# A change to a kernel

A Trainium2 kernel in Tile for eight cores. Each change is traced through the code before it is run; then its result is given, and at the end why.

## The inputs

From the reference program:

~~~python
kernel_name = 'mk_recurrent_d1_jaxref_r4_2a51d3'
~~~

The reference program's inputs, by name, type and shape, before any split over the cores:

~~~text
L0_attn_x: bfloat16 [8, 512, 512]
L0_attn_Wq: bfloat16 [512, 256]
L0_attn_Wk: bfloat16 [512, 256]
L0_attn_Wkg1: bfloat16 [512, 16]
L0_attn_Wkg2: bfloat16 [16, 256]
L0_attn_bkg2: bfloat16 [256]
L0_attn_Wv: bfloat16 [512, 512]
L0_attn_Wg: bfloat16 [512, 512]
L0_attn_bg: bfloat16 [512]
L0_attn_Wo: bfloat16 [512, 512]
L0_attn_ln1_w: bfloat16 [512]
L0_attn_ln2_w: bfloat16 [512]
L0_attn_W1: bfloat16 [512, 1408]
L0_attn_W3: bfloat16 [512, 1408]
L0_attn_W2: bfloat16 [1408, 512]
L0_ffn_U: bfloat16 [8, 512, 64]
L0_ffn_V: bfloat16 [8, 64, 512]
L0_ffn_W1: bfloat16 [512, 512]
L0_ffn_b1: bfloat16 [512]
L0_ffn_W2: bfloat16 [512, 8]
L0_ffn_b2: bfloat16 [8]
~~~

## The kernel

This version passes the check below.

~~~python
import math
import concourse.bass as bass
import concourse.tile as tile
from concourse import mybir
from concourse.replica_groups import get_cc_xor_peer_info
BF = mybir.dt.bfloat16
F32 = mybir.dt.float32
ACT = mybir.ActivationFunctionType
ALU = mybir.AluOpType
AX = mybir.AxisListType
EPS = 1e-5
ET = mybir.EngineType
def input_shard_spec():
    return {"L0_attn_x": (("core_a", "core_b", "hbm"), None, None)}
def kernel(tc, ins, outs):
    nc = tc.nc
    ins = {k: v[tuple(slice(None) for _ in v.shape)] for k, v in ins.items()}
    out = outs[0]
    x = ins["L0_attn_x"]
    pe, act, dve, pool, sp = nc.tensor, nc.scalar, nc.vector, nc.gpsimd, nc.sync
    with (
        tc.tile_pool(name="sb", bufs=1) as sb,
        tc.tile_pool(name="rot", bufs=2) as rot,
        tc.tile_pool(name="ps", bufs=1, space=bass.MemoryType.PSUM) as ps,
    ):
        nxt = {"a": 0, "b": 0}
        def bank(i, shape, dt=F32, name="pb"):
            return ps.tile(shape, dt, name=name, tag="bank%d" % i)
        def psa(shape, dt=F32, name="pa"):
            nxt["a"] += 1
            return bank((nxt["a"] - 1) % 4, shape, dt, name)
        def psb(shape, dt=F32, name="pb"):
            nxt["b"] += 1
            return bank(4 + (nxt["b"] - 1) % 4, shape, dt, name)
        eng = {ET.PE, ET.Activation, ET.DVE, ET.Pool, ET.SP}
        with tc.manual_schedule(engines=eng):
            emit(tc, nc, sb, rot, psa, psb, bank, nxt, ins, out)
def emit(tc, nc, sb, rot, psa, psb, bank, nxt, ins, out):
    pe, act, dve, pool, sp = nc.tensor, nc.scalar, nc.vector, nc.gpsimd, nc.sync
    x = ins["L0_attn_x"]
    act.preload_act_table_set("natural_log_exp_and_others")
    xs = sb.tile([128, 4, 512], BF, name="xs")
    xr = x[0].rearrange("(a p) d -> a p d", p=128)
    for a, e in enumerate((sp, act, sp, act)):
        e.dma_start(out=xs[:, a, :], in_=xr[a])
    def wload(eng, key, k, n):
        t = sb.tile([128, k, n], BF, name="w_" + key)
        eng.dma_start(out=t[:], in_=ins[key].rearrange("(k p) n -> p k n", p=128))
        return t
    pvb = sb.tile([128, 18], BF, name="pvb")
    off = {}
    o = 0
    for key, k in (("L0_attn_ln1_w", 4), ("L0_attn_bkg2", 2), ("L0_ffn_b1", 4), ("L0_attn_bg", 4), ("L0_attn_ln2_w", 4)):
        off[key] = o
        o += k
    def load_vec(eng, key, k):
        eng.dma_start(out=pvb[:, off[key]:off[key] + k], in_=ins[key].rearrange("(k p) -> p k", p=128))
    def pvec(key, i, n=1):
        return pvb[:, off[key] + i:off[key] + i + n]
    wkg1 = wload(sp, "L0_attn_Wkg1", 4, 16)
    wkg2 = sb.tile([16, 256], BF, name="wkg2")
    sp.dma_start(out=wkg2[:], in_=ins["L0_attn_Wkg2"])
    vn = sb.tile([128, 4, 512], BF, name="vn", tag="tO")
    sp.dma_start(out=vn[:], in_=ins["L0_ffn_V"].rearrange("(a b) r d -> (b r) a d", b=2))
    wk = wload(sp, "L0_attn_Wk", 4, 256)
    wq = wload(sp, "L0_attn_Wq", 4, 256)
    wv = wload(sp, "L0_attn_Wv", 4, 512)
    load_vec(sp, "L0_ffn_b1", 4)
    b2b = sb.tile([128, 8], BF, name="b2b")
    sp.dma_start(out=b2b[:], in_=ins["L0_ffn_b2"].partition_broadcast(128))
    load_vec(sp, "L0_attn_bg", 4)
    load_vec(sp, "L0_attn_ln2_w", 4)
    wf1 = wload(sp, "L0_ffn_W1", 4, 512)
    wf2 = wload(sp, "L0_ffn_W2", 4, 8)
    wg = wload(sp, "L0_attn_Wg", 4, 512)
    un = sb.tile([128, 8, 4, 64], BF, name="un", tag="tS")
    sp.dma_start(out=un[:], in_=ins["L0_ffn_U"].rearrange("k (p a) r -> p k a r", a=4))
    wo = wload(sp, "L0_attn_Wo", 4, 512)
    w1 = wload(sp, "L0_attn_W1", 4, 1408)
    w3 = wload(sp, "L0_attn_W3", 4, 1408)
    w2 = wload(sp, "L0_attn_W2", 11, 512)
    warm = sb.tile([128, 512], BF, name="warm")
    nc.vector.memset(warm[:], 0.0)
    def const(shape, name, dt=BF):
        return sb.tile(shape, dt, name=name)
    cbias = const([128, 5], "cbias", F32)
    for i, val in enumerate((EPS, EPS * EPS, 1.0, math.log(32 ** -0.5), 0.0)):
        pool.memset(cbias[:, i:i + 1], val)
    ident = const([128, 128], "ident")
    pool.memset(ident[:], 0.0)
    pool.affine_select(out=ident[:], in_=ident[:], compare_op=ALU.not_equal, fill=1.0, base=0,
                       pattern=[[-1, 128]], channel_multiplier=1)
    load_vec(pool, "L0_attn_ln1_w", 4)
    load_vec(pool, "L0_attn_bkg2", 2)
    lnw = const([128, 8], "lnw", F32)
    pool.tensor_copy(out=lnw[:, 0:4], in_=pvec("L0_attn_ln1_w", 0, 4))
    def band(t, val, nb, step, width):
        pool.memset(t, val)
        pool.affine_select(out=t, in_=t, compare_op=ALU.is_ge, fill=0.0, base=0,
                           pattern=[[-step, nb], [0, width]], channel_multiplier=1)
        pool.affine_select(out=t, in_=t, compare_op=ALU.is_ge, fill=0.0, base=step - 1,
                           pattern=[[step, nb], [0, width]], channel_multiplier=-1)
    bk16 = const([128, 8, 32], "bk16")
    band(bk16[:], 1.0, 8, 16, 32)
    tmask = const([128, 2, 128], "tmask")
    for hh in range(2):
        pool.tensor_copy(out=tmask[0:64, hh, :], in_=bk16[0:64, 0:4, :].rearrange("p a b -> p (a b)"))
        pool.tensor_copy(out=tmask[64:128, hh, :], in_=bk16[64:128, 4:8, :].rearrange("p a b -> p (a b)"))
    pmask = const([128, 2], "pmask", F32)
    pm4 = const([128, 4, 2], "pm4", F32)
    pool.tensor_copy(out=pm4[:], in_=bk16[:, :, 0].rearrange("p (a b) -> p a b", b=2))
    pool.tensor_tensor(out=pm4[:, 0:2], in0=pm4[:, 0:2], in1=pm4[:, 2:4], op=ALU.add)
    pool.tensor_tensor(out=pmask[:], in0=pm4[:, 0], in1=pm4[:, 1], op=ALU.add)
    cau = const([128, 128], "cau")
    pool.memset(cau[:], 1.0)
    pool.affine_select(out=cau[:], in_=cau[:], compare_op=ALU.is_ge, fill=0.0, base=0,
                       pattern=[[1, 128]], channel_multiplier=-1)
    causal = const([128, 64], "causal")
    pool.tensor_copy(out=causal[0:64, :], in_=cau[0:64, 0:64])
    pool.tensor_copy(out=causal[64:128, :], in_=cau[64:128, 64:128])
    wsum = sb.tile([128, 4, 16, 16], F32, name="wsum", tag="tA")
    wvv = wv[:].rearrange("p k (h d) -> p k h d", d=32)
    pool.tensor_tensor(out=wsum[:], in0=wvv[:, :, :, 0:16], in1=wvv[:, :, :, 16:32], op=ALU.add)
    for n in (8, 4, 2, 1):
        pool.tensor_tensor(out=wsum[:, :, :, 0:n], in0=wsum[:, :, :, 0:n], in1=wsum[:, :, :, n:2 * n], op=ALU.add)
    pool.tensor_scalar(out=wsum[:, :, :, 0:1], in0=wsum[:, :, :, 0:1], scalar1=1.0 / 32, scalar2=None, op0=ALU.mult)
    for k in range(4):
        pool.tensor_tensor(out=wvv[:, k], in0=wvv[:, k], in1=wsum[:, k, :, 0:1].to_broadcast([128, 16, 32]), op=ALU.subtract)
    nhalf = const([128, 4], "nhalf", F32)
    pool.memset(nhalf[:], -0.5)
    pool.tensor_copy(out=lnw[:, 4:8], in_=pvec("L0_attn_ln2_w", 0, 4))
    bd32 = const([128, 4, 32], "bd32")
    band(bd32[:], 1.0 / 32.0, 4, 32, 32)
    jsel = const([128, 4, 16], "jsel")
    pool.memset(jsel[:], 0.0)
    for g in range(4):
        pool.tensor_copy(out=jsel[:, g, 4 * g:4 * g + 4], in_=bd32[:, :, 0])
    rsel = const([16, 4, 128], "rsel")
    band(rsel[:].rearrange("p g (a b) -> p (g a) b", b=32), 1.0, 16, 1, 32)
    sel8 = const([8, 4, 128], "sel8")
    band(sel8[:].rearrange("p g (a b) -> p (g a) b", b=64), 1.0, 8, 1, 64)
    recv = sb.tile([128, 7, 2048], BF, name="recv")
    fin = sb.tile([128, 4, 512], BF, name="fin", tag="tM")
    units = [(0, 0, 512), (1, 0, 512), (2, 0, 512), (3, 0, 256), (3, 256, 256)]
    with tc.collective(replica_groups=[list(range(8))], shared_outs=[recv[:]], sems=len(units)) as cc:
        compute(locals())
        recv4 = recv[:].rearrange("p r (a d) -> p r a d", a=4)
        for arm in tc.SwitchCoreId([ET.Pool, ET.SP], n=128):
            rank = arm.logical % 8
            if rank == 0:
                cc.wait_entry_barrier(synchronizes=[recv[:]])
            for u, (a, c0, cn) in enumerate(units):
                cs = slice(c0, c0 + cn)
                if rank:
                    info = get_cc_xor_peer_info(arm.logical, rank)
                    cc.remote_dma(recv4[:, rank - 1, a, cs], fin[:, a, cs], remote_sem=cc.sems[u],
                                  pid=info.peer_pid, routing_id=info.peer_routing_id, dma_engine_mask=info.peer_dma_mask)
                else:
                    inc = sum(bin(get_cc_xor_peer_info(arm.logical ^ r, r).peer_dma_mask).count("1") for r in range(1, 8))
                    sp.dma_start(out=out[0, a * 128:a * 128 + 128, cs], in_=fin[:, a, cs])
                    cc.wait_inc(cc.sems[u], inc, acquire=[recv4[:, :, a, cs]])
                    sp.dma_start(out=out[1:8, a * 128:a * 128 + 128, cs].rearrange("r p d -> p r d"), in_=recv4[:, :, a, cs])
def compute(env):
    warm = env["warm"]
    (nc, tc, sb, rot, psa, psb, bank, pvec, units, fin) = (env[k] for k in "nc tc sb rot psa psb bank pvec units fin".split())
    (xs, wkg1, wkg2, wk, wq, wv, wf1, wf2, wg, vn, un, wo, w1, w3, w2) = (
        env[k] for k in "xs wkg1 wkg2 wk wq wv wf1 wf2 wg vn un wo w1 w3 w2".split())
    (cbias, ident, tmask, pmask, causal, b2b, nhalf, jsel, rsel, sel8, lnw) = (
        env[k] for k in "cbias ident tmask pmask causal b2b nhalf jsel rsel sel8 lnw".split())
    pe, act, dve, pool, sp = nc.tensor, nc.scalar, nc.vector, nc.gpsimd, nc.sync
    def proj(p, w, m, src):
        for k in range(4):
            pe.matmul(p[:], lhsT=w[:, k, m * 128:m * 128 + 128], rhs=src[:, k, :], start=k == 0, stop=k == 3)
        return p
    vT = sb.tile([128, 4, 512], BF, name="vT")
    uT = sb.tile([128, 4, 512], BF, name="uT", tag="tD")
    def vT_tr(d):
        p = psa([128, 512], BF, "ptv")
        for a in range(4):
            pe.transpose(p[:, a * 128:a * 128 + 128], vn[:, a, d * 128:d * 128 + 128], ident[:])
        return p
    xn = sb.tile([128, 4, 512], BF, name="xn")
    hn = sb.tile([128, 4, 512], BF, name="hn", tag="tH")
    xnT = sb.tile([128, 4, 512], BF, name="xnT")
    hT = sb.tile([128, 4, 512], BF, name="hT")
    mv = sb.tile([128, 4, 2], F32, name="mv")
    rr = sb.tile([128, 4, 2], F32, name="rr")
    st = sb.tile([128, 4, 6], F32, name="st")
    def ln_stats(half):
        for a in (2 * half, 2 * half + 1):
            dve.bn_stats(out=st[:, a, :], in_=xs[:, a, :])
            dve.bn_aggr(out=mv[:, a, :], in_=st[:, a, :])
        s = slice(2 * half, 2 * half + 2)
        act.activation(out=rr[:, s, 0], in_=mv[:, s, 1], func=ACT.Ln, bias=cbias[:, 0:1], scale=1.0)
        act.activation(out=rr[:, s, 1], in_=mv[:, s, 1], func=ACT.Ln, bias=cbias[:, 1:2], scale=1.0 + EPS)
        act.activation(out=rr[:, s, :], in_=rr[:, s, :], func=ACT.Exp, scale=-0.5)
    def normed(dst, a, i):
        dve.tensor_scalar(out=dst[:, a, :], in0=xs[:, a, :], scalar1=mv[:, a, 0:1], scalar2=rr[:, a, i:i + 1],
                          op0=ALU.subtract, op1=ALU.mult)
    def tr_half(src, half, name):
        pt = psb([128, 4, 256], BF, name)
        for b in range(2):
            for k in range(4):
                pe.transpose(pt[:, k, b * 128:b * 128 + 128], src[:, 2 * half + b, k * 128:k * 128 + 128], ident[:])
        return pt
    HS = [slice(0, 256), slice(256, 512)]
    wrm = bank(7, [128, 512], F32, "wrm")
    for _ in range(11):
        pe.matmul(wrm[:], lhsT=warm[:, 0:128], rhs=warm[:], start=True, stop=True)
    pv_ = [vT_tr(0), vT_tr(1)]
    ln_stats(0)
    ln_stats(1)
    act.copy(out=vT[:, 0, :], in_=pv_[0][:])
    act.copy(out=vT[:, 1, :], in_=pv_[1][:])
    for a in range(4):
        normed(hn, a, 1)
    pt = tr_half(hn, 0, "pth")
    for k in range(4):
        act.activation(out=hT[:, k, HS[0]], in_=pt[:, k, :], func=ACT.Copy, scale=lnw[:, k:k + 1])
    pv_ = [vT_tr(2), vT_tr(3)]
    pt = tr_half(hn, 1, "pth")
    for k in range(4):
        dve.tensor_scalar(out=hT[:, k, HS[1]], in0=pt[:, k, :], scalar1=lnw[:, k:k + 1], scalar2=None, op0=ALU.mult)
    act.copy(out=vT[:, 2, :], in_=pv_[0][:])
    act.copy(out=vT[:, 3, :], in_=pv_[1][:])
    g1 = psb([16, 512], F32, "g1")
    for k in range(4):
        pe.matmul(g1[:], lhsT=wkg1[:, k, :], rhs=hT[:, k, :], start=k == 0, stop=k == 3)
    g1s = sb.tile([16, 512], BF, name="g1s")
    act.copy(out=g1s[:], in_=g1[:])
    for a in range(4):
        normed(xn, a, 0)
    pk = [proj(psa([128, 512], F32, "pk0"), wk, 0, hT), None]
    az = sb.tile([128, 2, 512], F32, name="az", tag="tZ")
    mz = sb.tile([128, 2, 512], F32, name="mz", tag="tM")
    G = sb.tile([128, 2, 512], F32, name="G", tag="tG")
    D = sb.tile([128, 2, 512], F32, name="D", tag="tD")
    Gv = G[:].rearrange("p h (c t) -> p h c t", t=64)
    Dv = D[:].rearrange("p h (c t) -> p h c t", t=64)
    eq = sb.tile([128, 2, 512], BF, name="eq")
    ek = sb.tile([128, 2, 512], BF, name="ek")
    dc = sb.tile([128, 2, 7], F32, name="dc")
    zs = []
    for hh in range(2):
        z = psb([128, 512], F32, "z")
        pe.matmul(z[:], lhsT=wkg2[:, hh * 128:hh * 128 + 128], rhs=g1s[:], start=True, stop=True)
        zs.append(z)
    for hh in range(2):
        bz = pvec("L0_attn_bkg2", hh)
        act.activation(out=az[:, hh, :], in_=zs[hh][:], func=ACT.Abs, bias=bz, scale=1.0)
        act.activation(out=az[:, hh, :], in_=az[:, hh, :], func=ACT.Exp, scale=-1.0)
        act.activation(out=az[:, hh, :], in_=az[:, hh, :], func=ACT.Ln, bias=cbias[:, 2:3], scale=1.0)
    def m_z(hh):
        dve.tensor_scalar(out=mz[:, hh, :], in0=zs[hh][:], scalar1=pvec("L0_attn_bkg2", hh), scalar2=0.0, op0=ALU.add, op1=ALU.min)
    m_z(0)
    pt = tr_half(xn, 0, "ptx")
    dve.tensor_copy(out=xnT[:, :, HS[0]], in_=pt[:])
    m_z(1)
    pk[1] = proj(psa([128, 512], F32, "pk1"), wk, 1, hT)
    pt = tr_half(xn, 1, "ptx")
    pq = [proj(psa([128, 512], F32, "pq"), wq, hh, hT) for hh in range(2)]
    for hh in range(2):
        dve.tensor_tensor_scan(out=G[:, hh, :], data0=mz[:, hh, :], data1=az[:, hh, :], initial=0.0,
                               op0=ALU.add, op1=ALU.subtract)
        if hh == 0:
            dve.tensor_copy(out=xnT[:, :, HS[1]], in_=pt[:])
        dve.tensor_tensor(out=Dv[:, hh], in0=Gv[:, hh], in1=Gv[:, hh, :, 31:32].to_broadcast([128, 8, 64]), op=ALU.subtract)
        dve.tensor_scalar(out=D[:, hh, :], in0=D[:, hh, :], scalar1=640.0, scalar2=-640.0, op0=ALU.min, op1=ALU.max)
    dve.tensor_tensor(out=dc[:], in0=Gv[:, :, 1:8, 31], in1=Gv[:, :, 0:7, 31], op=ALU.subtract)
    hf = sb.tile([128, 4, 512], BF, name="hf")
    pf = []
    def ffn_mm(m):
        pf.append(proj(psb([128, 512], F32, "pf"), wf1, m, xnT))
    def ffn_act(m):
        act.activation(out=hf[:, m, :], in_=pf[m][:], func=ACT.Relu, bias=pvec("L0_ffn_b1", m), scale=1.0)
    def e_k(hh):
        act.activation(out=ek[:, hh, :], in_=D[:, hh, :], func=ACT.Exp, scale=-1.0 / 16, bias=cbias[:, 3:4])
    def e_q(hh):
        act.activation(out=eq[:, hh, :], in_=D[:, hh, :], func=ACT.Exp, scale=1.0 / 16)
    kt = sb.tile([128, 2, 512], BF, name="kt")
    qt = sb.tile([128, 2, 512], BF, name="qt")
    qm = sb.tile([128, 2, 2, 512], BF, name="qm")
    v = sb.tile([128, 4, 512], BF, name="v")
    def qm0(hh):
        dve.tensor_scalar(out=qm[:, hh, 0, :], in0=qt[:, hh, :], scalar1=pmask[:, 0:1], scalar2=None, op0=ALU.mult)
    def qm1(hh):
        act.activation(out=qm[:, hh, 1, :], in_=qt[:, hh, :], func=ACT.Copy, scale=pmask[:, 1:2])
    def v_mm(a):
        p = psb([128, 512], F32, "pv")
        for k in range(4):
            pe.matmul(p[:], lhsT=hT[:, k, a * 128:a * 128 + 128], rhs=wv[:, k, :], start=k == 0, stop=k == 3)
        return p
    def v_ev(a, p):
        act.copy(out=v[:, a, :], in_=p[:])
    for m in range(4):
        ffn_mm(m)
    e_k(0)
    e_q(0)
    ffn_act(0)
    e_k(1)
    e_q(1)
    act.activation(out=dc[:], in_=dc[:], func=ACT.Exp, scale=1.0 / 16)
    for hh in range(2):
        dve.tensor_tensor(out=kt[:, hh, :], in0=pk[hh][:], in1=ek[:, hh, :], op=ALU.mult)
        dve.tensor_tensor(out=qt[:, hh, :], in0=pq[hh][:], in1=eq[:, hh, :], op=ALU.mult)
        qm0(hh)
    ffn_act(1)
    ffn_act(2)
    qm1(0)
    qm1(1)
    ffn_act(3)
    A = sb.tile([128, 2, 4, 8, 64], BF, name="A", tag="tA")
    T = sb.tile([128, 8, 2, 128], BF, name="T")
    def scores(half):
        banks = [bank(i, [128, 8, 64], F32, "psc") for i in range(4)]
        for al in range(2):
            a = 2 * half + al
            for hh in range(2):
                for par in range(2):
                    slot = al * 4 + hh * 2 + par
                    for e in range(2):
                        tsl = slice(a * 128 + e * 64, a * 128 + e * 64 + 64)
                        for rg in range(4):
                            r = slice(32 * rg, 32 * rg + 32)
                            pe.matmul(banks[rg][64 * e:64 * e + 64, slot, :], lhsT=kt[r, hh, tsl], rhs=qm[r, hh, par, tsl],
                                      start=True, stop=True, tile_position=(32 * rg, 64 * e))
        return banks
    def A_evac(half, rg, banks):
        dve.tensor_tensor(out=A[:, half, rg], in0=banks[rg][:],
                          in1=causal[:].unsqueeze(1).to_broadcast([128, 8, 64]), op=ALU.mult)
    ktk = sb.tile([128, 4, 256], BF, name="ktk")
    p0 = v_mm(0)
    v_ev(0, p0)
    p1 = v_mm(1)
    v_ev(1, p1)
    pt = bank(6, [128, 4, 256], BF, "ptk")
    for a in range(4):
        for hh in range(2):
            pe.transpose(pt[:, a, hh * 128:hh * 128 + 128], kt[:, hh, a * 128:a * 128 + 128], ident[:])
    dve.tensor_copy(out=ktk[:], in_=pt[:])
    banks = scores(0)
    env["nxt"]["b"] = 3
    p2 = v_mm(2)
    v_ev(2, p2)
    p3 = v_mm(3)
    v_ev(3, p3)
    for rg in range(4):
        A_evac(0, rg, banks)
    lg = bank(5, [128, 4, 8], F32, "plg")
    for a in range(4):
        for m in range(4):
            pe.matmul(lg[:, a, :], lhsT=hf[:, m, a * 128:a * 128 + 128], rhs=wf2[:, m, :], start=m == 0, stop=m == 3)
    lgs = sb.tile([128, 4, 8], F32, name="lgs")
    sm = sb.tile([128, 4, 1], F32, name="sm")
    al_ = sb.tile([128, 4, 8], BF, name="al_")
    dve.tensor_tensor(out=lgs[:], in0=lg[:], in1=b2b[:].unsqueeze(1).to_broadcast([128, 4, 8]), op=ALU.add)
    dve.tensor_reduce(out=sm[:, :, 0], in_=lgs[:], axis=AX.X, op=ALU.max)
    dve.tensor_tensor(out=lgs[:], in0=lgs[:], in1=sm[:].to_broadcast([128, 4, 8]), op=ALU.subtract)
    act.activation(out=lgs[:], in_=lgs[:], func=ACT.Exp)
    act.preload_act_table_set("silu_and_others")
    ups = [[None, None], [None, None]]
    for ah in range(2):
        for e in range(2):
            ups[e][ah] = bank((6, 4, 7, 5)[2 * ah + e], [128, 2, 2, 128], F32, "pu")
            for al in range(2):
                a = 2 * ah + al
                if 2 * a + e == 7:
                    continue
                for hh in range(2):
                    for j in range(2):
                        g = 2 * hh + j
                        pe.matmul(ups[e][ah][64 * j:64 * j + 64, al, hh, :],
                                  lhsT=ktk[64 * e:64 * e + 64, a, g * 64:g * 64 + 64],
                                  rhs=v[64 * e:64 * e + 64, a, g * 128:g * 128 + 128], start=True, stop=True)
    def U(c):
        return ups[c % 2][c // 4][:, (c // 2) % 2]
    def chain_X(c, P):
        X = rot.tile([128, 2, 128], F32, name="X")
        dve.tensor_tensor(out=X[:], in0=P, in1=dc[:, :, c:c + 1].to_broadcast([128, 2, 128]), op=ALU.mult)
        pool.tensor_tensor(out=T[:, c + 1], in0=X[:], in1=tmask[:], op=ALU.mult)
        return X
    def chain_P(c, X):
        P = rot.tile([128, 2, 128], F32, name="P")
        dve.tensor_tensor(out=P[:], in0=X[:], in1=U(c + 1), op=ALU.add)
        return P[:]
    soft = [lambda: dve.tensor_reduce(out=sm[:, :, 0], in_=lgs[:], axis=AX.X, op=ALU.add),
            lambda: dve.reciprocal(out=sm[:], in_=sm[:]),
            lambda: dve.tensor_tensor(out=al_[:], in0=lgs[:], in1=sm[:].to_broadcast([128, 4, 8]), op=ALU.mult)]
    banks = scores(1)
    Pc = U(0)
    for c in range(7):
        X = chain_X(c, Pc)
        if soft:
            soft.pop(0)()
        if 1 <= c <= 4:
            A_evac(1, c - 1, banks)
        if c < 6:
            Pc = chain_P(c, X)
    env["nxt"]["a"] = 0
    sg = sb.tile([128, 4, 512], BF, name="sg", tag="tG")
    for g in range(4):
        p = proj(psa([128, 512], F32, "pg"), wg, g, hT)
        act.activation(out=sg[:, g, :], in_=p[:], func=ACT.Silu, bias=pvec("L0_attn_bg", g), scale=1.0)
    act.preload_act_table_set("natural_log_exp_and_others")
    pat = bank(6, [8, 512], BF, "pat")
    for a in range(4):
        pe.transpose(pat[:, a * 128:a * 128 + 128], al_[:, a, :], ident[:])
    alT = sb.tile([8, 512], BF, name="alT")
    act.copy(out=alT[:], in_=pat[:])
    for q in range(4):
        p = bank((4, 6, 7, 5)[q], [128, 4, 128], BF, "ptu")
        for a in range(4):
            for kk in range(2):
                pe.transpose(p[64 * kk:64 * kk + 64, a, :], un[:, 2 * q + kk, a, :], ident[:])
        act.copy(out=uT[:, q, :].rearrange("p (j a) -> p a j", a=4), in_=p[:])
    vxs = sb.tile([128, 4, 512], BF, name="vxs", tag="tH")
    env["nxt"]["b"] = 0
    def vx(q):
        pab = psb([128, 512], F32, "pab")
        pe.matmul(pab[:], lhsT=sel8[:, q, :], rhs=alT[:], start=True, stop=True)
        ab = rot.tile([128, 512], BF, name="ab")
        act.copy(out=ab[:], in_=pab[:])
        p = proj(psb([128, 512], F32, "pvx"), vT, q, xnT)
        dve.tensor_tensor(out=vxs[:, q, :], in0=p[:], in1=ab[:], op=ALU.mult)
    vx(0)
    ob = [[bank(2 * e + j, [128, 2, 4, 64], F32, "po") for j in range(2)] for e in range(2)]
    for a in range(4):
        for e in range(2):
            c = 2 * a + e
            if c == 0:
                continue
            for hh in range(2):
                for j in range(2):
                    first = hh == 0 and c in (1, 2)
                    pe.matmul(ob[e][j][:, hh, a, :], lhsT=T[64 * j:64 * j + 64, c, hh, :],
                              rhs=qt[64 * j:64 * j + 64, hh, c * 64:c * 64 + 64],
                              start=first, stop=False, skip_group_check=True)
    for a in range(4):
        for rg in range(4):
            for hh in range(2):
                for par in range(2):
                    head = hh * 8 + rg * 2 + par
                    jg = head % 4
                    pair = (head // 4) % 2
                    slot = (a % 2) * 4 + hh * 2 + par
                    for e in range(2):
                        pe.matmul(ob[e][pair][32 * jg:32 * jg + 32, hh, a, :],
                                  lhsT=v[64 * e:64 * e + 64, a, head * 32:head * 32 + 32],
                                  rhs=A[64 * e:64 * e + 64, a // 2, rg, slot, :],
                                  start=False, stop=True, skip_group_check=True, tile_position=(64 * e, 32 * jg))
    sq = sb.tile([128, 4, 512], BF, name="sq", tag="tS")
    w = sb.tile([128, 4, 512], BF, name="w", tag="tO")
    def perm(t, e, j):
        return t[:].rearrange("p (h j) (a e t) -> p j e h a t", j=2, e=2, t=64)[:, j, e]
    for e in range(2):
        for j in range(2):
            act.activation(out=perm(sq, e, j), in_=ob[e][j][:], func=ACT.Square)
            dve.tensor_tensor(out=perm(w, e, j), in0=ob[e][j][:], in1=perm(sg, e, j), op=ALU.mult)
    vx(1)
    vx(2)
    env["nxt"]["a"] = 0
    pvar = psa([16, 512], F32, "pvar")
    for g in range(4):
        pe.matmul(pvar[:], lhsT=jsel[:, g, :], rhs=sq[:, g, :], start=g == 0, stop=g == 3)
    lnv = sb.tile([16, 512], F32, name="lnv")
    rstd = sb.tile([16, 512], BF, name="rstd")
    act.activation(out=lnv[:], in_=pvar[:], func=ACT.Ln, bias=cbias[0:16, 0:1], scale=1.0)
    act.activation(out=rstd[:], in_=lnv[:], func=ACT.Exp, scale=-0.5)
    vx(3)
    act.preload_act_table_set("silu_and_others")
    gff = sb.tile([128, 4, 512], BF, name="gff", tag="tG")
    ccx = sb.tile([128, 4, 512], F32, name="ccx", tag="tA")
    x1 = sb.tile([128, 4, 512], F32, name="x1")
    xn2 = sb.tile([128, 4, 512], BF, name="xn2", tag="tO")
    h2T = sb.tile([128, 4, 512], BF, name="h2T", tag="tS")
    ms = sb.tile([128, 4], F32, name="ms")
    r2 = sb.tile([128, 4], F32, name="r2")
    def u_mm(a):
        p = psb([128, 512], F32, "puo")
        for q in range(4):
            pe.matmul(p[:], lhsT=vxs[:, q, a * 128:a * 128 + 128], rhs=uT[:, q, :], start=q == 0, stop=q == 3)
        return p
    def u_act(a, p):
        act.activation(out=gff[:, a, :], in_=p[:], func=ACT.Silu)
    def wo_out(a):
        p = psb([128, 512], F32, "pwo")
        for g in range(4):
            pe.matmul(p[:], lhsT=og[:, g, a * 128:a * 128 + 128], rhs=wo[:, g, :], start=g == 0, stop=g == 3)
        dve.tensor_tensor(out=x1[:, a, :], in0=p[:], in1=xn[:, a, :], op=ALU.add)
        junk = rot.tile([128, 512], BF, name="junk")
        act.activation(out=junk[:], in_=x1[:, a, :], func=ACT.Square, scale=512 ** -0.5, accum_out=ms[:, a:a + 1])
    def ln2(a):
        dve.tensor_scalar(out=ms[:, a:a + 1], in0=ms[:, a:a + 1], scalar1=EPS, scalar2=None, op0=ALU.add)
        pool.tensor_tensor(out=r2[:, a:a + 1], in0=ms[:, a:a + 1], in1=nhalf[:, 0:1], op=ALU.pow)
    def ln2_apply(a):
        dve.tensor_scalar(out=xn2[:, a, :], in0=x1[:, a, :], scalar1=r2[:, a:a + 1], scalar2=None, op0=ALU.mult)
    def h2_half(half):
        pt = tr_half(xn2, half, "pt2")
        for k in range(4):
            if half == 0 and k % 2:
                act.activation(out=h2T[:, k, HS[half]], in_=pt[:, k, :], func=ACT.Copy, scale=lnw[:, 4 + k:5 + k])
            else:
                dve.tensor_scalar(out=h2T[:, k, HS[half]], in0=pt[:, k, :], scalar1=lnw[:, 4 + k:5 + k], scalar2=None, op0=ALU.mult)
    og = sb.tile([128, 4, 512], BF, name="og", tag="tZ")
    for g in range(4):
        p = psa([128, 512], F32, "prb")
        pe.matmul(p[:], lhsT=rsel[:, g, :], rhs=rstd[:], start=True, stop=True)
        dve.tensor_tensor(out=og[:, g, :], in0=p[:], in1=w[:, g, :], op=ALU.mult)
    u_act(0, u_mm(0))
    u_act(1, u_mm(1))
    wo_out(0)
    wo_out(1)
    ln2(0)
    ln2(1)
    ln2_apply(0)
    ln2_apply(1)
    wo_out(2)
    wo_out(3)
    u_act(2, u_mm(2))
    h2_half(0)
    u_act(3, u_mm(3))
    ln2(2)
    ln2(3)
    ln2_apply(2)
    ln2_apply(3)
    for a in range(4):
        pool.tensor_tensor(out=ccx[:, a, :], in0=x1[:, a, :], in1=gff[:, a, :], op=ALU.mult)
        pool.tensor_tensor(out=ccx[:, a, :], in0=ccx[:, a, :], in1=xs[:, a, :], op=ALU.add)
    hm = sb.tile([128, 11, 512], BF, name="hm")
    def up(t0, n, per):
        ts = slice(t0, t0 + n)
        for m0 in range(0, 11, per):
            if t0 == 0 and m0 == 2:
                h2_half(1)
            nm = min(per, 11 - m0)
            p = psa([128, 2, per, n], F32, "pw13")
            for i, wt in enumerate((w1, w3)):
                for mi in range(nm):
                    m = m0 + mi
                    for k in range(4):
                        pe.matmul(p[:, i, mi, :], lhsT=wt[:, k, m * 128:m * 128 + 128], rhs=h2T[:, k, ts], start=k == 0, stop=k == 3)
            s1 = rot.tile([128, 2, 128] if per == 2 else [128, 1, 256], BF, name="s1")
            act.activation(out=s1[:, 0:nm], in_=p[:, 0, 0:nm], func=ACT.Silu)
            dve.tensor_tensor(out=hm[:, m0:m0 + nm, ts], in0=p[:, 1, 0:nm], in1=s1[:, 0:nm], op=ALU.mult)
    def down(u):
        a, c0, cn = units[u]
        cs = slice(c0, c0 + cn)
        p = psb([128, 512], F32, "pw2")
        for m in range(11):
            pe.matmul(p[:, 0:cn], lhsT=hm[:, m, a * 128:a * 128 + 128], rhs=w2[:, m, cs], start=m == 0, stop=m == 10)
        y = rot.tile([128, 512], F32, name="y")
        dve.tensor_tensor(out=y[:, 0:cn], in0=p[:, 0:cn], in1=gff[:, a, cs], op=ALU.mult)
        dve.tensor_tensor(out=fin[:, a, cs], in0=y[:, 0:cn], in1=ccx[:, a, cs], op=ALU.add)
    up(0, 256, 1)
    down(0)
    down(1)
    up(256, 128, 2)
    down(2)
    up(384, 128, 2)
    down(3)
    down(4)
~~~

## The check

Each version is built for the chip and then run in the instruction-level simulator with its race detector on. The run must end, and the outputs must be finite and agree with the reference within bounds. A version can fail by a data race, a semaphore race, a deadlock, NaN or inf, wrong values, a read of memory that it has not written, or a refusal by the build. The simulator fills memory that was never written with NaN and refuses most reads of bytes that still belong to an earlier tile. Tile gives a tile its slot at its first write; tiles of one tag take their slots in the order in which the code first writes them, while other ready work may be reordered; a deadlock over slots is found when the kernel is built. The race detector takes semaphore waits and drains, with what follows from them, as order. Queue order serves between TensorE's matmuls and transposes, except in the row-tile case below; on another engine it does not order a compute instruction's write after an earlier compute instruction's read, whatever the distance. It also counts as data races, when nothing orders them, two engines on one PSUM bank and 32-partition quadrant, reads included; two matmuls from different row tiles of one tiling mode into one bank and quadrant; and two Pool instructions in which different Q7 cores both read or both write the same 16 partitions, the cores being counted from each operand's start partition. A wait on an engine's compute instruction covers its earlier compute instructions. Most reads of SBUF or PSUM bytes last written under another tensor's name are refused, padding included.

## Change 1, to the kernel above

~~~diff
--- before.py
+++ after.py
@@ -210,27 +210,25 @@
     pv_ = [vT_tr(0), vT_tr(1)]
     ln_stats(0)
     ln_stats(1)
-    act.copy(out=vT[:, 0, :], in_=pv_[0][:])
-    act.copy(out=vT[:, 1, :], in_=pv_[1][:])
     for a in range(4):
         normed(hn, a, 1)
     pt = tr_half(hn, 0, "pth")
     for k in range(4):
         act.activation(out=hT[:, k, HS[0]], in_=pt[:, k, :], func=ACT.Copy, scale=lnw[:, k:k + 1])
-    pv_ = [vT_tr(2), vT_tr(3)]
+    pv_ += [vT_tr(2), vT_tr(3)]
     pt = tr_half(hn, 1, "pth")
     for k in range(4):
         dve.tensor_scalar(out=hT[:, k, HS[1]], in0=pt[:, k, :], scalar1=lnw[:, k:k + 1], scalar2=None, op0=ALU.mult)
-    act.copy(out=vT[:, 2, :], in_=pv_[0][:])
-    act.copy(out=vT[:, 3, :], in_=pv_[1][:])
+    act.copy(out=vT[:, 0, :], in_=pv_[0][:])
     g1 = psb([16, 512], F32, "g1")
     for k in range(4):
         pe.matmul(g1[:], lhsT=wkg1[:, k, :], rhs=hT[:, k, :], start=k == 0, stop=k == 3)
     g1s = sb.tile([16, 512], BF, name="g1s")
     act.copy(out=g1s[:], in_=g1[:])
+    for d in range(1, 4):
+        act.copy(out=vT[:, d, :], in_=pv_[d][:])
     for a in range(4):
         normed(xn, a, 0)
-    pk = [proj(psa([128, 512], F32, "pk0"), wk, 0, hT), None]
     az = sb.tile([128, 2, 512], F32, name="az", tag="tZ")
     mz = sb.tile([128, 2, 512], F32, name="mz", tag="tM")
     G = sb.tile([128, 2, 512], F32, name="G", tag="tG")
@@ -240,30 +238,33 @@
     eq = sb.tile([128, 2, 512], BF, name="eq")
     ek = sb.tile([128, 2, 512], BF, name="ek")
     dc = sb.tile([128, 2, 7], F32, name="dc")
+    px = tr_half(xn, 0, "ptx")
     zs = []
     for hh in range(2):
         z = psb([128, 512], F32, "z")
         pe.matmul(z[:], lhsT=wkg2[:, hh * 128:hh * 128 + 128], rhs=g1s[:], start=True, stop=True)
         zs.append(z)
-    for hh in range(2):
-        bz = pvec("L0_attn_bkg2", hh)
-        act.activation(out=az[:, hh, :], in_=zs[hh][:], func=ACT.Abs, bias=bz, scale=1.0)
+    def abs_z(hh):
+        act.activation(out=az[:, hh, :], in_=zs[hh][:], func=ACT.Abs, bias=pvec("L0_attn_bkg2", hh), scale=1.0)
+    def log_z(hh):
         act.activation(out=az[:, hh, :], in_=az[:, hh, :], func=ACT.Exp, scale=-1.0)
         act.activation(out=az[:, hh, :], in_=az[:, hh, :], func=ACT.Ln, bias=cbias[:, 2:3], scale=1.0)
     def m_z(hh):
         dve.tensor_scalar(out=mz[:, hh, :], in0=zs[hh][:], scalar1=pvec("L0_attn_bkg2", hh), scalar2=0.0, op0=ALU.add, op1=ALU.min)
+    dve.tensor_copy(out=xnT[:, :, HS[0]], in_=px[:])
+    abs_z(0)
+    m_z(1)
+    log_z(0)
     m_z(0)
-    pt = tr_half(xn, 0, "ptx")
-    dve.tensor_copy(out=xnT[:, :, HS[0]], in_=pt[:])
-    m_z(1)
-    pk[1] = proj(psa([128, 512], F32, "pk1"), wk, 1, hT)
-    pt = tr_half(xn, 1, "ptx")
+    abs_z(1)
+    log_z(1)
+    px = tr_half(xn, 1, "ptx")
+    dve.tensor_copy(out=xnT[:, :, HS[1]], in_=px[:])
+    pk = [proj(psa([128, 512], F32, "pk"), wk, hh, hT) for hh in range(2)]
     pq = [proj(psa([128, 512], F32, "pq"), wq, hh, hT) for hh in range(2)]
     for hh in range(2):
         dve.tensor_tensor_scan(out=G[:, hh, :], data0=mz[:, hh, :], data1=az[:, hh, :], initial=0.0,
                                op0=ALU.add, op1=ALU.subtract)
-        if hh == 0:
-            dve.tensor_copy(out=xnT[:, :, HS[1]], in_=pt[:])
         dve.tensor_tensor(out=Dv[:, hh], in0=Gv[:, hh], in1=Gv[:, hh, :, 31:32].to_broadcast([128, 8, 64]), op=ALU.subtract)
         dve.tensor_scalar(out=D[:, hh, :], in0=D[:, hh, :], scalar1=640.0, scalar2=-640.0, op0=ALU.min, op1=ALU.max)
     dve.tensor_tensor(out=dc[:], in0=Gv[:, :, 1:8, 31], in1=Gv[:, :, 0:7, 31], op=ALU.subtract)
@@ -302,6 +303,7 @@
     act.activation(out=dc[:], in_=dc[:], func=ACT.Exp, scale=1.0 / 16)
     for hh in range(2):
         dve.tensor_tensor(out=kt[:, hh, :], in0=pk[hh][:], in1=ek[:, hh, :], op=ALU.mult)
+    for hh in range(2):
         dve.tensor_tensor(out=qt[:, hh, :], in0=pq[hh][:], in1=eq[:, hh, :], op=ALU.mult)
         qm0(hh)
     ffn_act(1)
@@ -329,24 +331,19 @@
         dve.tensor_tensor(out=A[:, half, rg], in0=banks[rg][:],
                           in1=causal[:].unsqueeze(1).to_broadcast([128, 8, 64]), op=ALU.mult)
     ktk = sb.tile([128, 4, 256], BF, name="ktk")
-    p0 = v_mm(0)
-    v_ev(0, p0)
-    p1 = v_mm(1)
-    v_ev(1, p1)
-    pt = bank(6, [128, 4, 256], BF, "ptk")
+    pvs = [v_mm(0)]
+    pt = psb([128, 4, 256], BF, "ptk")
     for a in range(4):
         for hh in range(2):
             pe.transpose(pt[:, a, hh * 128:hh * 128 + 128], kt[:, hh, a * 128:a * 128 + 128], ident[:])
     dve.tensor_copy(out=ktk[:], in_=pt[:])
+    v_ev(0, pvs[0])
     banks = scores(0)
-    env["nxt"]["b"] = 3
-    p2 = v_mm(2)
-    v_ev(2, p2)
-    p3 = v_mm(3)
-    v_ev(3, p3)
+    for a in range(1, 4):
+        v_ev(a, v_mm(a))
     for rg in range(4):
         A_evac(0, rg, banks)
-    lg = bank(5, [128, 4, 8], F32, "plg")
+    lg = psb([128, 4, 8], F32, "plg")
     for a in range(4):
         for m in range(4):
             pe.matmul(lg[:, a, :], lhsT=hf[:, m, a * 128:a * 128 + 128], rhs=wf2[:, m, :], start=m == 0, stop=m == 3)
@@ -361,7 +358,7 @@
     ups = [[None, None], [None, None]]
     for ah in range(2):
         for e in range(2):
-            ups[e][ah] = bank((6, 4, 7, 5)[2 * ah + e], [128, 2, 2, 128], F32, "pu")
+            ups[e][ah] = psb([128, 2, 2, 128], F32, "pu")
             for al in range(2):
                 a = 2 * ah + al
                 if 2 * a + e == 7:
@@ -374,47 +371,47 @@
                                   rhs=v[64 * e:64 * e + 64, a, g * 128:g * 128 + 128], start=True, stop=True)
     def U(c):
         return ups[c % 2][c // 4][:, (c // 2) % 2]
-    def chain_X(c, P):
-        X = rot.tile([128, 2, 128], F32, name="X")
-        dve.tensor_tensor(out=X[:], in0=P, in1=dc[:, :, c:c + 1].to_broadcast([128, 2, 128]), op=ALU.mult)
-        pool.tensor_tensor(out=T[:, c + 1], in0=X[:], in1=tmask[:], op=ALU.mult)
-        return X
-    def chain_P(c, X):
-        P = rot.tile([128, 2, 128], F32, name="P")
-        dve.tensor_tensor(out=P[:], in0=X[:], in1=U(c + 1), op=ALU.add)
-        return P[:]
+    P = [sb.tile([128, 2, 128], F32, name="P%d" % i) for i in range(3)]
+    def chain_T(c):
+        for hh in range(2):
+            pool.scalar_tensor_tensor(out=T[:, c + 1, hh], in0=P[c % 3][:, hh], scalar=dc[:, hh, c:c + 1], in1=tmask[:, hh],
+                                      op0=ALU.mult, op1=ALU.mult)
+    def chain_P(c):
+        for hh in range(2):
+            dve.scalar_tensor_tensor(out=P[(c + 1) % 3][:, hh], in0=P[c % 3][:, hh], scalar=dc[:, hh, c:c + 1], in1=U(c + 1)[:, hh],
+                                     op0=ALU.mult, op1=ALU.add)
     soft = [lambda: dve.tensor_reduce(out=sm[:, :, 0], in_=lgs[:], axis=AX.X, op=ALU.add),
             lambda: dve.reciprocal(out=sm[:], in_=sm[:]),
             lambda: dve.tensor_tensor(out=al_[:], in0=lgs[:], in1=sm[:].to_broadcast([128, 4, 8]), op=ALU.mult)]
     banks = scores(1)
-    Pc = U(0)
+    dve.tensor_copy(out=P[0][:], in_=U(0))
     for c in range(7):
-        X = chain_X(c, Pc)
+        chain_T(c)
+        if c < 6:
+            chain_P(c)
         if soft:
             soft.pop(0)()
-        if 1 <= c <= 4:
-            A_evac(1, c - 1, banks)
-        if c < 6:
-            Pc = chain_P(c, X)
+        if c <= 3:
+            A_evac(1, c, banks)
     env["nxt"]["a"] = 0
     sg = sb.tile([128, 4, 512], BF, name="sg", tag="tG")
     for g in range(4):
         p = proj(psa([128, 512], F32, "pg"), wg, g, hT)
         act.activation(out=sg[:, g, :], in_=p[:], func=ACT.Silu, bias=pvec("L0_attn_bg", g), scale=1.0)
-    act.preload_act_table_set("natural_log_exp_and_others")
-    pat = bank(6, [8, 512], BF, "pat")
+    env["nxt"]["b"] = env["nxt"]["b"] % 4
+    pat = psb([8, 512], BF, "pat")
     for a in range(4):
         pe.transpose(pat[:, a * 128:a * 128 + 128], al_[:, a, :], ident[:])
     alT = sb.tile([8, 512], BF, name="alT")
-    act.copy(out=alT[:], in_=pat[:])
+    dve.tensor_copy(out=alT[:], in_=pat[:])
     for q in range(4):
-        p = bank((4, 6, 7, 5)[q], [128, 4, 128], BF, "ptu")
+        p = psb([128, 4, 128], BF, "ptu")
         for a in range(4):
             for kk in range(2):
                 pe.transpose(p[64 * kk:64 * kk + 64, a, :], un[:, 2 * q + kk, a, :], ident[:])
-        act.copy(out=uT[:, q, :].rearrange("p (j a) -> p a j", a=4), in_=p[:])
+        dve.tensor_copy(out=uT[:, q, :].rearrange("p (j a) -> p a j", a=4), in_=p[:])
+    act.preload_act_table_set("natural_log_exp_and_others")
     vxs = sb.tile([128, 4, 512], BF, name="vxs", tag="tH")
-    env["nxt"]["b"] = 0
     def vx(q):
         pab = psb([128, 512], F32, "pab")
         pe.matmul(pab[:], lhsT=sel8[:, q, :], rhs=alT[:], start=True, stop=True)
@@ -422,7 +419,6 @@
         act.copy(out=ab[:], in_=pab[:])
         p = proj(psb([128, 512], F32, "pvx"), vT, q, xnT)
         dve.tensor_tensor(out=vxs[:, q, :], in0=p[:], in1=ab[:], op=ALU.mult)
-    vx(0)
     ob = [[bank(2 * e + j, [128, 2, 4, 64], F32, "po") for j in range(2)] for e in range(2)]
     for a in range(4):
         for e in range(2):
@@ -452,10 +448,15 @@
     w = sb.tile([128, 4, 512], BF, name="w", tag="tO")
     def perm(t, e, j):
         return t[:].rearrange("p (h j) (a e t) -> p j e h a t", j=2, e=2, t=64)[:, j, e]
+    def sq_op(e, j):
+        act.activation(out=perm(sq, e, j), in_=ob[e][j][:], func=ACT.Square)
+    def w_op(e, j):
+        dve.tensor_tensor(out=perm(w, e, j), in0=ob[e][j][:], in1=perm(sg, e, j), op=ALU.mult)
     for e in range(2):
         for j in range(2):
-            act.activation(out=perm(sq, e, j), in_=ob[e][j][:], func=ACT.Square)
-            dve.tensor_tensor(out=perm(w, e, j), in0=ob[e][j][:], in1=perm(sg, e, j), op=ALU.mult)
+            sq_op(e, j)
+            w_op(1 - e, j)
+    vx(0)
     vx(1)
     vx(2)
     env["nxt"]["a"] = 0
@@ -497,10 +498,7 @@
     def h2_half(half):
         pt = tr_half(xn2, half, "pt2")
         for k in range(4):
-            if half == 0 and k % 2:
-                act.activation(out=h2T[:, k, HS[half]], in_=pt[:, k, :], func=ACT.Copy, scale=lnw[:, 4 + k:5 + k])
-            else:
-                dve.tensor_scalar(out=h2T[:, k, HS[half]], in0=pt[:, k, :], scalar1=lnw[:, 4 + k:5 + k], scalar2=None, op0=ALU.mult)
+            dve.tensor_scalar(out=h2T[:, k, HS[half]], in0=pt[:, k, :], scalar1=lnw[:, 4 + k:5 + k], scalar2=None, op0=ALU.mult)
     og = sb.tile([128, 4, 512], BF, name="og", tag="tZ")
     for g in range(4):
         p = psa([128, 512], F32, "prb")
~~~

### Trace

1. The diff, hunk by hunk.
 - Prologue: four `ptv` tiles stay open in banks 0 to 3. The `vT` copies move to around `g1s`, and `pk0` leaves this place.
 - z part: `px` now precedes `z`. Abs, log and `m_z` are reordered. `px` half 1 is copied before the scans, and both `pk` projections follow it.
 - `kt` for both hh comes before `qt`.
 - v and ktk: `psb` rotation replaces explicit banks, and `ptk`, `lg` and `ups` rotate too.
 - Chain: rotating `X` and `P` are replaced by three `sb` tiles `P0..P2`, with `scalar_tensor_tensor` on Pool and on DVE. `A_evac(1, c)` runs at c = 0..3.
 - `pat` and `ptu` come from `psb`, and `alT` and `uT` are evacuated by DVE. The table preload moves down.
 - `vx(0)` goes after `sq`/`w`, whose pairing is crossed. `h2_half` is all DVE.

2. psa banks. `vT_tr(0..3)` take 0, 1, 2, 3. `nxt["a"]` is then 4, so `pk` takes 0 and 1 and `pq` takes 2 and 3. Can `pk` in bank 0 wait for ever on the `vT` copies? ACT's order is hT half 0, `vT` 0, `g1s`, `vT` 1..3, then `abs_z(0)`. Those need only `ptv`, `pth` and `g1`, all earlier on PE than `pk`. No cycle.

3. psb banks, by count. `pth` 4 and 5, `g1` 6, `px` 7, `z` 4 and 5, second `px` 6, `pf` 7, 4, 5, 6, `pv` 0 in 7, `ptk` 4, `pv` 1..3 in 5, 6, 7, `lg` 4, `ups` 5, 6, 7, 4. That is 21 calls. `env["nxt"]["b"] % 4` gives 1, which leaves the position alone. Then `pat` 5, `ptu` 6, 7, 4, 5, `vx(0)` 6 and 7, `vx(1)` 4 and 5, `vx(2)` 6 and 7, `vx(3)` 4 and 5, `u_mm` 6 and 7, `wo_out(0..3)` 4, 5, 6, 7, `u_mm(2)` 4, `h2_half(0)` 5, `u_mm(3)` 6, `h2_half(1)` 7.

4. Do the early reuses close? `px` in bank 7 follows `wrm`, written by PE and never read. `z` 0 in bank 4 needs the four ACT reads of `pth`. `z` 1 in bank 5 needs the DVE hT half 1 reads. The second `px` in bank 6 needs `g1s`, and ACT reaches that after one `vT` copy. `pf` 0 in 7 needs DVE's first `px` copy. `pf` 1 in 4 needs `abs_z(0)` and `m_z(0)`. `pf` 2 in 5 needs `m_z(1)` and `abs_z(1)`. `pf` 3 in 6 needs the second `px` copy. None of these waits for a later PE instruction.

5. The crossed z reads: ACT issues abs0, log0, abs1, log1, and DVE issues m1, m0. Tile serializes a same-bank pair in emission order, so m0 waits for abs0 and abs1 waits for m1. m1 stands ahead of m0 and waits only for `z` 1. No cycle, and no two engines meet on one bank.

6. v and ktk. `pv` 0 in bank 7 waits for `ffn_act(0)`. `ptk` in 4 waits for `ffn_act(1)`, `pv` 1 in 5 for `ffn_act(2)`, `pv` 2 in 6 for `ffn_act(3)`, and `pv` 3 in 7 for `v_ev(0)`. ACT's `qm1` sits before `ffn_act(3)` and needs `qt`, thus `pq` and `eq`, all earlier. `scores(0)` needs `qm` and the release of `pk` and `pq` by `kt` and `qt`. PE meets it after the transposes, and DVE's `ktk` copy follows those. `v_ev(0)` stands after `ktk` in the text but on another engine. Closed.

7. `lg` in 4 waits for the `ktk` copy. `ups`: [0][0] in 5 after `v_ev(1)`, [1][0] in 6 after `v_ev(2)`, [0][1] in 7 after `v_ev(3)`, [1][1] in 4 after DVE's `lgs` add. All of those are emitted earlier and need no later PE work.

8. Chain arithmetic. c = 0: P[0] = U(0). T[1] = P[0]·dc0·tmask, and P[1] = P[0]·dc0 + U(1). c = 3: T[4] comes from P[0], and P[1] = P[0]·dc3 + U(4). c = 6: T[7] comes from P[0] and no `chain_P` runs. The old X = P·dc is the same product. U(7), which no matmul writes, is not read, because c < 6 stops at U(6). `dc[:, hh, c:c + 1]` stays within 7 columns. T[0] is not read, since c == 0 is skipped in the `ob` loop.

9. Could overwriting P race? `chain_P(c)` writes P[(c+1)%3], last read by `chain_T(c-2)` on Pool and `chain_P(c-2)` on DVE. For c = 2 that is P[0]. The Pool read is a cross-engine dependency that Tile tracks. The DVE read needs more than queue order: `chain_P(2)` reads P[2], written by `chain_P(1)`, and that read-after-write wait covers earlier DVE instructions, `chain_P(0)` among them. In the chain Pool waits on DVE only for the copy into `P[0]` or for an earlier `chain_P`, so the two engines cannot block each other.

10. Operand legality. Pool reads `P` (f32 SBUF), `dc` (f32 [128,1]) and `tmask` (bf16 SBUF), and writes `T` (bf16 SBUF). No PSUM is involved, as the Trainium skill demands of GpSimd. All operands start at partition 0, so each Q7 core keeps its own 16 partitions. The skill does not say whether Pool takes `scalar_tensor_tensor`, and this stays a residual risk. On DVE the instruction has one PSUM tensor, `U`, and one SBUF tensor, `P`. The Trainium skill's VectorE limit is one PSUM tensor input, so this is legal. Each hh slice is [128,128] on every operand.

11. Names and space. `name="P%d"` gives three distinct tiles. `wload` shows that the tag follows the name, else all the weights would share one slot of `sb`. The three take 3 KiB, while the removed rotating X and P took 4 KiB, so SBUF shrinks.

12. `scores(1)` in banks 0..3 needs `A_evac(0, rg)`, earlier on DVE. `A_evac(1, 0..3)` follow at c = 0..3, so all four are written, before `pg` reuses the banks.

13. `pat` in bank 5 waits for U(0) and U(2). `ptu` in 6 waits for U(1) and U(3), in 7 for U(4) and U(6), in 4 for U(5), and in 5 for the `alT` copy. DVE's chain needs no later PE result, and `soft` has written `al_` by c = 2. The new DVE copies read bf16 from PSUM and write SBUF, which is legal. `uT` shares tag tD with `D`, whose last readers `e_k` and `e_q` are long past.

14. The table preload now follows the Silu loop directly on ACT, because the moved copies were the only ACT work between. The next Ln and Exp still come after it, and Silu is finished before it.

15. `sq` and `w`: ACT runs s00, s01, s10, s11, and DVE runs w10, w11, w00, w01. s10 waits for w10, and w00 waits for s00, so there is no cycle. Every (e, j) is covered once in both. `vx(0)` afterwards uses banks 6 and 7 after `uT` copies 0 and 1. `vxs` (tag tH) follows `hn`, last read by PE in `pth`.

16. Tail. `u_mm(0)` in 6 waits for ACT's `ab` copy, and `u_mm(1)` in 7 for DVE's `vxs`. `wo_out(2)` waits for `u_act(0)`, `h2_half(0)` in 5 for the x1 add of `wo_out(1)`, and `h2_half(1)` in 7 for that of `wo_out(3)`. `h2T` (tag tS) follows `sq`, last read by the `pvar` matmuls. All waits point backward.

17. Weighing. No data race, cycle, unwritten read or wrong formula follows from the steps. The riskiest new access is DVE's reuse of the `P` tiles against Pool's reads, closed by Tile's dependency and by `in0=P[c % 3][:, hh]` chaining on DVE. What remains is the builder's view of Pool's `scalar_tensor_tensor`. The forecast is that the version passes.

Verdict before the run: it passes the check (chance of passing: 77 in 100).

### Result

The version was refused by the build.

~~~text
ValueError: I-665: Engine Pool is invalid for TensorScalarPtr instruction. Must be DVE. A scalar_tensor_tensor runs only on the Vector engine (DVE), and the compiler refuses the program. Use nc.vector.scalar_tensor_tensor
~~~

## Trying a fix

Steps 10 and 17 left this open: the builder's view of Pool's `scalar_tensor_tensor`. Error I-665 rejects `TensorScalarPtr` on Pool, which `chain_T` issues as `pool.scalar_tensor_tensor`. It is the only such call on Pool; `chain_P` uses DVE. The engine must change, while the fused product stays.

~~~diff
--- before.py
+++ after.py
@@ -375,5 +375,5 @@
     def chain_T(c):
         for hh in range(2):
-            pool.scalar_tensor_tensor(out=T[:, c + 1, hh], in0=P[c % 3][:, hh], scalar=dc[:, hh, c:c + 1], in1=tmask[:, hh],
+            dve.scalar_tensor_tensor(out=T[:, c + 1, hh], in0=P[c % 3][:, hh], scalar=dc[:, hh, c:c + 1], in1=tmask[:, hh],
                                       op0=ALU.mult, op1=ALU.mult)
     def chain_P(c):
~~~

`chain_T` now uses the engine the message names, with the same operands, all in SBUF from partition 0. No tile or byte is added. `chain_P(c)` rewrites a P last read by `chain_T(c-2)`; its wait on `chain_P(c-1)` covers that earlier DVE read. DVE's chain still needs no later PE result. A second build refusal or race hidden by the first is the remaining risk, and it weighs lightly. Chance of passing: 86 in 100.

The patched version passed the check.

The pass confirms that the builder takes `scalar_tensor_tensor` on DVE and that no second fault was hidden; the patched version was not run on a chip. The patch cures the fault. It gives up Pool's part in the chain: 14 more instructions stand on DVE. The engine had to change only because the fused product was kept: without the fusion, Pool could make the product by two `tensor_tensor` multiplies. The try names `chain_T(c-2)` as the last reader of the rewritten P; `chain_P(c-2)` reads that tile after it, and the same wait on `chain_P(c-1)` covers both reads.

## Why change 1 failed

The deciding rule is that `scalar_tensor_tensor` is an instruction of DVE alone, whatever its operands; it comes from the message. Before the change these lines were protected by their form: DVE made the product with `dc` by `tensor_tensor`, and Pool applied `tmask` with another `tensor_tensor`, which Pool also runs elsewhere in the kernel.

The trace in hindsight. Step 17 went wrong. Step 10 left open whether Pool takes `scalar_tensor_tensor`, then step 17 forecast a pass over that open question. Step 10's checks of dtypes, memories and partitions hold, and the question it left open was the right one. Step 17 ranked DVE's reuse of the `P` tiles as the riskiest new access and let legal operands outweigh the unanswered question of the instruction on its engine.

The printed code gave a warning: before this change Pool's compute calls are only `memset`, `affine_select`, `tensor_copy`, `tensor_tensor` and `tensor_scalar`. `scalar_tensor_tensor` is new to the kernel on both engines. The Trainium skill's VectorE page names it among Vector instructions. That is a hint, not a proof; the restriction itself is known from the message.

The bank rotation in step 3 recounts correctly: 21 calls, remainder 1, `pat` in bank 5. The trace named no second fault, and the patched version's pass showed none. The two results printed here do not show Step 9's order between Pool's reads of `P` and DVE's writes, because the failing version was not built and the patched version has both on DVE.

To carry over. When a change fuses two elementwise operations into `scalar_tensor_tensor`, check that the chosen engine accepts that instruction at all, separately from whether its operands are legal; the builder takes it on DVE only, so the fused form has to run there, as in the patched version.
